# ViT tower in raw Bass (patch embedding, windowed attention, top-2 MoE of LSTM experts): the sync engine's waits when it stores transposed router weights and masks to DRAM scratch

A Trainium2 kernel in raw Bass, reviewed for correctness before it was run.

## The reference

~~~python
import numpy as np
import jax
import jax.numpy as jnp
def _softmax(x, axis=-1):
    return jax.nn.softmax(x, axis=axis)
def _gelu(x):
    return jax.nn.gelu(x, approximate=True)
def _silu(x):
    return jax.nn.silu(x)
def _sigmoid(x):
    return jax.nn.sigmoid(x)
def _layernorm(x, axis=-1, eps=1e-05):
    m = jnp.mean(x, axis=axis, keepdims=True)
    v = jnp.var(x, axis=axis, keepdims=True)
    return (x - m) / jnp.sqrt(v + eps)
def _scatter_add(tgt, idx, src, axis=0):
    return tgt.at[idx].add(src)
def _segment_sum(src, seg, n):
    return jax.ops.segment_sum(src, seg, n)
kernel_name = 'mk_vit_tower_d1_tok_img512_r4_8607b3'
def setup_inputs(seed: int=0):
    np.random.seed(seed)
    _w = jnp.asarray
    def _rec_inputs():
        import jax
        import jax.numpy as jnp
        _rk = jax.random.key(seed)
        x = -0.000356955 + 1 * jax.random.normal(jax.random.fold_in(_rk, 1), (128, 3, 64, 64), jnp.float32)
        return x
    x = _rec_inputs()
    def _L0_tok_setup():
        import jax, jax.numpy as jnp
        import numpy as np
        key = jax.random.key(seed)
        k1, k2, k3 = jax.random.split(key, 3)
        B, C, H, W = (128, 3, 224, 224)
        E, p = (128, 16)
        K = C * p * p
        img = jax.random.normal(k1, (B, C, H, W), dtype=jnp.float32)
        w = jax.random.normal(k2, (E, K), dtype=jnp.float32) * (1.0 / np.sqrt(K))
        b = jax.random.normal(k3, (E,), dtype=jnp.float32)
        return {'img': img, 'w': w, 'b': b, 'patch_size': p}
    _L0_tok_all = _L0_tok_setup()
    _L0_tok_in = {k: v for k, v in _L0_tok_all.items() if k in ('w', 'b')}
    del _L0_tok_all
    def _L0_attn_setup():
        import jax, jax.numpy as jnp
        import numpy as np
        NUM_HEADS = 8
        WINDOW_SIZES = (9, 17)
        key = jax.random.key(seed)
        k1, k2, k3 = jax.random.split(key, 3)
        B, N, C = (2, 512, 128)
        x = jax.random.normal(k1, (B, N, C), dtype=jnp.float32)
        qkv_w = jax.random.normal(k2, (3 * C, C), dtype=jnp.float32) * C ** (-0.5)
        proj_w = jax.random.normal(k3, (C, C), dtype=jnp.float32) * C ** (-0.5)
        proj_b = jnp.zeros((C,), dtype=jnp.float32)
        return {'x': x, 'qkv_w': qkv_w, 'proj_w': proj_w, 'proj_b': proj_b}
    _L0_attn_all = _L0_attn_setup()
    _L0_attn_in = {k: v for k, v in _L0_attn_all.items() if k in ('qkv_w', 'proj_w', 'proj_b')}
    del _L0_attn_all
    def _L0_ffn_setup():
        import jax, jax.numpy as jnp
        import numpy as np
        S, B, I, O, H, E, K = (128, 32, 128, 128, 128, 8, 2)
        def _expert(x_seq, Wi, Wh, b, Wo, bo):
            Bsz = x_seq.shape[1]
            Hd = Wh.shape[0]
            def step(carry, xt):
                h, c = carry
                gates = xt @ Wi + h @ Wh + b
                i_, f_, g_, o_ = jnp.split(gates, 4, axis=-1)
                c = jax.nn.sigmoid(f_) * c + jax.nn.sigmoid(i_) * jnp.tanh(g_)
                h = jax.nn.sigmoid(o_) * jnp.tanh(c)
                return ((h, c), h @ Wo + bo)
            init = (jnp.zeros((Bsz, Hd), x_seq.dtype), jnp.zeros((Bsz, Hd), x_seq.dtype))
            _, ys = jax.lax.scan(step, init, x_seq)
            return ys
        key = jax.random.key(seed)
        ks = jax.random.split(key, 6)
        s = 0.02
        return {'x': jax.random.normal(ks[0], (S, B, I), dtype=jnp.float32), 'router_w': jax.random.normal(ks[1], (I, E), dtype=jnp.float32) * s, 'router_b': jnp.zeros((E,), dtype=jnp.float32), 'Wi': jax.random.normal(ks[2], (E, I, 4 * H), dtype=jnp.float32) * s, 'Wh': jax.random.normal(ks[3], (E, H, 4 * H), dtype=jnp.float32) * s, 'b': jnp.zeros((E, 4 * H), dtype=jnp.float32), 'Wo': jax.random.normal(ks[4], (E, H, O), dtype=jnp.float32) * s, 'bo': jnp.zeros((E, O), dtype=jnp.float32)}
    _L0_ffn_all = _L0_ffn_setup()
    _L0_ffn_in = {k: v for k, v in _L0_ffn_all.items() if k in ('router_w', 'router_b', 'Wi', 'Wh', 'b', 'Wo', 'bo')}
    del _L0_ffn_all
    return {'x': x, 'L0_tok_w': _L0_tok_in['w'], 'L0_tok_b': _L0_tok_in['b'], 'L0_attn_qkv_w': _L0_attn_in['qkv_w'], 'L0_attn_proj_w': _L0_attn_in['proj_w'], 'L0_attn_proj_b': _L0_attn_in['proj_b'], 'L0_ffn_router_w': _L0_ffn_in['router_w'], 'L0_ffn_router_b': _L0_ffn_in['router_b'], 'L0_ffn_Wi': _L0_ffn_in['Wi'], 'L0_ffn_Wh': _L0_ffn_in['Wh'], 'L0_ffn_b': _L0_ffn_in['b'], 'L0_ffn_Wo': _L0_ffn_in['Wo'], 'L0_ffn_bo': _L0_ffn_in['bo']}
def reference(x, L0_tok_w, L0_tok_b, L0_attn_qkv_w, L0_attn_proj_w, L0_attn_proj_b, L0_ffn_router_w, L0_ffn_router_b, L0_ffn_Wi, L0_ffn_Wh, L0_ffn_b, L0_ffn_Wo, L0_ffn_bo):
    import jax
    import jax.numpy as jnp
    def _L0_tok_ref(img, w, b, patch_size):
        import jax, jax.numpy as jnp
        import numpy as np
        B, C, H, W = img.shape
        p = patch_size
        Hp, Wp = (H // p, W // p)
        S = Hp * Wp
        patches = img.reshape(B, C, Hp, p, Wp, p)
        patches = patches.transpose(0, 2, 4, 1, 3, 5).reshape(B, S, C * p * p)
        out = jnp.einsum('bsk,ek->bse', patches, w) + b
        return out
    def _L0_attn_ref(x, qkv_w, proj_w, proj_b):
        import jax, jax.numpy as jnp
        import numpy as np
        NUM_HEADS = 8
        WINDOW_SIZES = (9, 17)
        B, N, C = x.shape
        H = NUM_HEADS
        D = C // H
        qkv = (x @ qkv_w.T).reshape(B, N, 3, H, D)
        q = qkv[:, :, 0].transpose(0, 2, 1, 3)
        k = qkv[:, :, 1].transpose(0, 2, 1, 3)
        v = qkv[:, :, 2].transpose(0, 2, 1, 3)
        scale = D ** (-0.5)
        scores = jnp.einsum('bhnd,bhmd->bhnm', q, k) * scale
        idx = jnp.arange(N)
        dist = jnp.abs(idx[:, None] - idx[None, :])
        max_neg = -jnp.finfo(scores.dtype).max
        out = jnp.zeros_like(q)
        for ws in WINDOW_SIZES:
            mask = dist <= ws // 2
            masked = jnp.where(mask[None, None], scores, max_neg)
            attn = jax.nn.softmax(masked, axis=-1)
            out = out + jnp.einsum('bhnm,bhmd->bhnd', attn, v)
        out = out / len(WINDOW_SIZES)
        out = out.transpose(0, 2, 1, 3).reshape(B, N, C)
        return out @ proj_w.T + proj_b
    def _L0_ffn_ref(x, router_w, router_b, Wi, Wh, b, Wo, bo):
        import jax, jax.numpy as jnp
        import numpy as np
        S, B, I, O, H, E, K = (128, 32, 128, 128, 128, 8, 2)
        def _expert(x_seq, Wi, Wh, b, Wo, bo):
            Bsz = x_seq.shape[1]
            Hd = Wh.shape[0]
            def step(carry, xt):
                h, c = carry
                gates = xt @ Wi + h @ Wh + b
                i_, f_, g_, o_ = jnp.split(gates, 4, axis=-1)
                c = jax.nn.sigmoid(f_) * c + jax.nn.sigmoid(i_) * jnp.tanh(g_)
                h = jax.nn.sigmoid(o_) * jnp.tanh(c)
                return ((h, c), h @ Wo + bo)
            init = (jnp.zeros((Bsz, Hd), x_seq.dtype), jnp.zeros((Bsz, Hd), x_seq.dtype))
            _, ys = jax.lax.scan(step, init, x_seq)
            return ys
        S_, B_, I_ = x.shape
        N = S_ * B_
        flat_x = x.reshape(N, I_)
        logits = flat_x @ router_w + router_b
        top_vals, top_idx = jax.lax.top_k(logits, K)
        rw = jax.nn.softmax(top_vals, axis=1)
        mask = (top_idx.T[:, None, :] == jnp.arange(E)[None, :, None]).astype(x.dtype)
        expert_x = (mask[..., None] * flat_x[None, None]).reshape(K, E, S_, B_, I_)
        run_e = jax.vmap(_expert, in_axes=(0, 0, 0, 0, 0, 0))
        run_ke = jax.vmap(run_e, in_axes=(0, None, None, None, None, None))
        out = run_ke(expert_x, Wi, Wh, b, Wo, bo)
        out = out.reshape(K, E, N, -1)
        y = jnp.einsum('ken,nk,keno->no', mask, rw, out)
        return y.reshape(S_, B_, -1)
    h = _L0_tok_ref(x, L0_tok_w, L0_tok_b, 16)
    h = h + _L0_attn_ref(_layernorm(h, axis=-1), L0_attn_qkv_w, L0_attn_proj_w, L0_attn_proj_b)
    h = h + _L0_ffn_ref(_layernorm(h, axis=-1), L0_ffn_router_w, L0_ffn_router_b, L0_ffn_Wi, L0_ffn_Wh, L0_ffn_b, L0_ffn_Wo, L0_ffn_bo)
    return h
_drawn_inputs = setup_inputs
def setup_inputs(seed=0):
    import zlib
    import numpy as np
    out = dict(_drawn_inputs(seed))
    spreads = {'L0_attn_proj_b': (0.0, 0.1),
     'L0_ffn_router_b': (0.0, 0.293),
     'L0_ffn_b': (0.0, 0.8),
     'L0_ffn_bo': (0.0, 0.1)}
    factors = {'L0_ffn_Wi': 8.0, 'L0_ffn_Wh': 8.0, 'L0_ffn_Wo': 6.974}
    for name, (base, spread) in spreads.items():
        noise = np.random.default_rng([zlib.crc32(name.encode()), seed]).standard_normal(out[name].shape)
        drawn = base * np.exp(spread * noise) if base else spread * noise
        out[name] = jnp.asarray(drawn.astype(out[name].dtype))
    for name, factor in factors.items():
        out[name] = (out[name] * factor).astype(out[name].dtype)
    return out
~~~

## The kernel before

This version read memory that it had not written, or went out of bounds:

~~~text
RuntimeError: Attempt to read data for sbuf tensor ckT (id: 20) accessed memory that's uninitialized
~~~

~~~python
from contextlib import ExitStack
import concourse.bass as bass
from concourse import mybir
ALU = mybir.AluOpType
ACT = mybir.ActivationFunctionType
AX_X = mybir.AxisListType.X
F32 = mybir.dt.float32
I32 = mybir.dt.int32
P = 128
IMAGES = 128
PATCHES = 16
TOKENS = IMAGES * PATCHES
KCH = 6
HEADS, DH = 8, 16
EXPERTS, TOPK = 8, 2
GATES = 4 * P
ROW_TILES = 4
SUPER = ROW_TILES * P
NSUPER = TOKENS // SUPER
STREAMS = 2
ROUNDS = NSUPER // STREAMS
LN_EPS = 1e-5
RSQRT_GUESS = float(0x5F3759DF)
NEWTON = 3
BIG = 3.0e38
SEQ = EXPERTS * TOPK * PATCHES
HALF = SEQ // 2
UNROLL = 4
BODIES = IMAGES // UNROLL
C_IDENT = 0
C_BAND = 128
C_OWN = 160
C_RANK = 166
C_COLS = 174
def vit_moe_lstm_kernel(nc, patches, tok_w, tok_b, qkv_w, proj_w, proj_b, router_w, router_b,
                        w_in, w_hid, gate_b, w_out, out_b, consts, out):
    with ExitStack() as ctx:
        def sb(name, shape, dt=F32):
            return ctx.enter_context(nc.sbuf_tensor(name, shape, dt))
        def sem(name):
            return ctx.enter_context(nc.semaphore(name))
        quads = [ctx.enter_context(nc.psum_tensor(f"quad{z}", [P, 4, 512], F32)) for z in range(2)]
        gate_bank = [[quads[0][:, 2 * g + par, :] for par in range(2)] for g in range(2)]
        turned = [quads[1][:, g, :] for g in range(2)]
        cst = sb("cst", [P, C_COLS])
        ident = cst[:, C_IDENT:C_IDENT + P]
        tokw = sb("tokw", [P, KCH, P])
        tokb = sb("tokb", [P, 1])
        qkvw = sb("qkvw", [P, 3, P])
        projw = sb("projw", [P, P])
        projb = sb("projb", [P, P])
        rw_sb = sb("rw_sb", [P, EXPERTS])
        rb_sb = sb("rb_sb", [P, EXPERTS])
        wi = sb("wi", [P, EXPERTS, GATES])
        wh = sb("wh", [P, EXPERTS, GATES])
        wo = sb("wo", [P, EXPERTS, P])
        bo2 = sb("bo2", [2 * EXPERTS, P])
        h2 = sb("h2", [P, NSUPER * ROW_TILES, P])
        xT = sb("xT", [P, TOKENS])
        ckT = sb("ckT", [2 * SEQ // PATCHES, TOKENS])
        mix = sb("mix", [P, EXPERTS, TOKENS])
        w0 = sb("w0", [P, EXPERTS, GATES // 2])
        sizes = {"pt": KCH * SUPER, "hT": SUPER, "h1": SUPER, "xn": SUPER, "xnT": SUPER, "qT": SUPER,
                 "kx": 2 * SUPER, "vt": SUPER, "s_a": SUPER, "s_b": SUPER, "s_e": SUPER, "s_p": SUPER,
                 "axT": 2 * SUPER, "oT": SUPER}
        work = sb("work", [P, sum(sizes.values())])
        B = []
        for flat in (work[:, :], mix[:, :, :].rearrange("p e n -> p (e n)")):
            at, one = 0, {}
            for name, size in sizes.items():
                one[name] = flat[:, at:at + size]
                at += size
            one["pt"] = one["pt"].rearrange("p (c n) -> p c n", c=KCH)
            for name in ("h1", "xn", "vt"):
                one[name + "_f"] = one[name]
                one[name] = one[name].rearrange("p (t c) -> p t c", c=P)
            one["ax"] = one["kx"]
            one["kx"] = one["kx"].rearrange("p (h n) -> p h n", h=2)
            B.append(one)
        st = sb("st", [P, STREAMS, 8, 32])
        sti = sb("sti", [P, STREAMS, ROW_TILES], I32)
        bn = sb("bn", [P, STREAMS, ROW_TILES, 6])
        lg = sb("lg", [P, STREAMS, 6, ROW_TILES, EXPERTS])
        ck = sb("ck", [P, STREAMS, ROW_TILES, P])
        xm = sb("xm", [P, 2, SEQ])
        hs = sb("hs", [P, 2, SEQ])
        gt = sb("gt", [P, 2, 6 * P])
        prod = sb("prod", [P, 2, 2 * P])
        thc = sb("thc", [P, 2, P])
        hc = sb("hc", [P, SEQ])
        mst = sb("mst", [P, 2, 2 * SEQ])
        cst_s = work[:, 4 * SUPER:4 * SUPER + 4 * SEQ].rearrange("p (h n) -> p h n", h=2)
        yT = [work[:, z * SUPER:(z + 1) * SUPER] for z in range(2)]
        scr_c = nc.dram_tensor("scr_c", [IMAGES, 16, PATCHES], F32).ap()
        scr_m = nc.dram_tensor("scr_m", [IMAGES, 16, PATCHES], F32).ap()
        names = """const_in w_small_in w_big_in w_out_in w0_in bias_in shift_ready w_ready scr_stored
            wprep xm_ready hc_done mixed ones_ready tiles_open dve_done""".split()
        S = {n: sem(n) for n in names}
        names = """patches_in embedded hT_ready h1_tr h1_ready xn_ready xn_tr xnT_ready qkv_ready q_copied v_copied
            kx_ready scores_ready split_ready shifted exp_ready axT_ready heads_ready oT_ready proj_ready h2_ready
            xn2_ready xn2_tr xn2T_ready router_ready gap_ready gexp_ready ck_ready ck_tr ckT_ready
            gates_ready t_ready c_ready tr_ready thc_ready h_ready m_in c_in prod_ready
            yT_psum yT_ready y_tr y_ready y_out""".split()
        pair = {n: [sem(f"{n}{z}") for z in range(2)] for n in names}
        block = ctx.enter_context(nc.Block())
        patches_v = patches.rearrange("(c p) n -> p c n", p=P)
        out_v = out.rearrange("(t p) c -> p t c", p=P)
        @block.sync
        def _(sp):
            def load_patches(z, i):
                sp.dma_start(B[z]["pt"], patches_v[:, :, bass.ds((i * STREAMS + z) * SUPER, SUPER)]
                             ).then_inc(pair["patches_in"][z], 16)
            sp.dma_start(tokw[:, :, :], tok_w.rearrange("(c p) n -> p c n", p=P)).then_inc(S["w_small_in"], 16)
            load_patches(0, 0)
            sp.dma_start(tokb[:, :], tok_b).then_inc(S["w_small_in"], 16)
            sp.dma_start(cst[:, :], consts).then_inc(S["const_in"], 16)
            load_patches(1, 0)
            sp.dma_start(qkvw[:, :, :], qkv_w.rearrange("p (t n) -> p t n", t=3)).then_inc(S["w_small_in"], 16)
            sp.dma_start(projw[:, :], proj_w).then_inc(S["w_small_in"], 16)
            sp.dma_start(projb[:, :], proj_b.partition_broadcast(P)).then_inc(S["w_small_in"], 16)
            sp.dma_start(rw_sb[:, :], router_w).then_inc(S["w_small_in"], 16)
            sp.dma_start(rb_sb[:, :], router_b.partition_broadcast(P)).then_inc(S["w_small_in"], 16)
            sp.dma_start(wi[:, :, :], w_in.rearrange("e p n -> p e n")).then_inc(S["w_big_in"], 16)
            sp.dma_start(w0[:, :, :], w_in[:, 0, 0:GATES // 2].partition_broadcast(P)).then_inc(S["w0_in"], 16)
            sp.dma_start(wh[:, :, :], w_hid.rearrange("e p n -> p e n")).then_inc(S["w_big_in"], 16)
            sp.dma_start(wo[:, :, :], w_out.rearrange("e p n -> p e n")).then_inc(S["w_out_in"], 16)
            sp.dma_start(bo2[:, :], out_b).then_inc(S["w_out_in"], 16)
            for z in range(STREAMS):
                sp.wait_ge(pair["embedded"][z], 1)
                load_patches(z, 1)
            sp.wait_ge(S["shift_ready"], 1)
            sp.dma_start(w0[:, :, :], w_in[:, 0, GATES // 2:].partition_broadcast(P)).then_inc(S["w0_in"], 16)
            sp.wait_ge(S["shift_ready"], 2)
            sp.dma_start(wi[0:1, :, :], gate_b.rearrange("e n -> (e n)").partition_broadcast(1)
                         .rearrange("o (e n) -> o e n", e=EXPERTS)).then_inc(S["bias_in"], 16)
            with sp.Fori(0, ROUNDS) as i:
                for z in range(STREAMS):
                    n = i * STREAMS + z
                    sp.wait_ge(pair["ckT_ready"][z], i + 1)
                    for r, scr in ((0, scr_c), (16, scr_m)):
                        sp.dma_start(scr[bass.ds(n * 32, 32), :, :].rearrange("s k b -> k s b"),
                                     ckT[r:r + 16, bass.ds(n * SUPER, SUPER)].rearrange("k (s b) -> k s b", b=PATCHES)
                                     ).then_inc(S["scr_stored"], 16)
            sp.wait_ge(S["scr_stored"], 32 * NSUPER)
            def load_masks(j, half):
                src = scr_m[bass.ds(j * UNROLL + 2 * half, 2), :, :].rearrange("s k b -> (s k b)")
                sp.dma_start(mst[1:P, half, :], src.partition_broadcast(P - 1)).then_inc(pair["m_in"][half], 16)
            def load_weights(j, half):
                src = scr_c[bass.ds(j * UNROLL + 2 * half, 2), :, :].rearrange("s k b -> (s k b)")
                sp.dma_start(cst_s[:, half, :], src.partition_broadcast(P)).then_inc(pair["c_in"][half], 16)
            for half in range(2):
                load_masks(0, half)
                load_weights(0, half)
            with sp.Fori(0, BODIES - 1) as j:
                sp.wait_ge(S["xm_ready"], j * UNROLL + 2)
                load_masks(j + 1, 0)
                sp.wait_ge(S["xm_ready"], j * UNROLL + 4)
                load_masks(j + 1, 1)
                sp.wait_ge(S["hc_done"], j * UNROLL + 2 + 2)
                load_weights(j + 1, 0)
                sp.wait_ge(S["hc_done"], j * UNROLL + 4 + 2)
                load_weights(j + 1, 1)
            with sp.Fori(0, ROUNDS) as w:
                for z in range(2):
                    sp.wait_ge(pair["y_ready"][z], w + 2)
                    rows = bass.ds((w * 2 + z) * ROW_TILES, ROW_TILES)
                    sp.dma_start(out_v[:, rows, :], h2[:, rows, :]).then_inc(pair["y_out"][z], 16)
            for z in range(2):
                sp.wait_ge(pair["y_out"][z], 16 * ROUNDS)
        @block.tensor
        def _(pe):
            def tiles(z, bank):
                return [quads[z][:, bank, t * P:(t + 1) * P] for t in range(ROW_TILES)]
            def turn_rows(z, bank, rows, ready):
                for t in range(ROW_TILES):
                    m = pe.transpose(tiles(z, bank)[t], rows[t], ident)
                m.then_inc(pair[ready][z], 1)
            pe.wait_ge(S["w_small_in"], 16 * 7)
            pe.wait_ge(S["const_in"], 16)
            with pe.Fori(0, ROUNDS) as i:
                for z in range(STREAMS):
                    pe.wait_ge(pair["patches_in"][z], (i + 1) * 16)
                    pe.wait_ge(pair["ckT_ready"][z], i + 1)
                    for c in range(KCH):
                        m = pe.matmul(quads[z][:, 0, :], tokw[:, c, :], B[z]["pt"][:, c, :],
                                      start=c == 0, stop=c == KCH - 1)
                    m.then_inc(pair["embedded"][z], 1)
                for z in range(STREAMS):
                    pe.wait_ge(pair["hT_ready"][z], i + 1)
                    turn_rows(z, 1, [B[z]["hT"][:, t * P:(t + 1) * P] for t in range(ROW_TILES)], "h1_tr")
                for z in range(STREAMS):
                    pe.wait_ge(pair["xn_ready"][z], i + 1)
                    turn_rows(z, 2, [B[z]["xn"][:, t, :] for t in range(ROW_TILES)], "xn_tr")
                for z in range(STREAMS):
                    xnT = B[z]["xnT"]
                    pe.wait_ge(pair["xnT_ready"][z], i + 1)
                    pe.matmul(quads[z][:, 0, :], qkvw[:, 0, :], xnT, start=True, stop=True)
                    pe.matmul(quads[z][:, 1, :], qkvw[:, 1, :], xnT, start=True, stop=True)
                    for t in range(ROW_TILES):
                        m = pe.matmul(tiles(z, 3)[t], xnT[:, t * P:(t + 1) * P], qkvw[:, 2, :], start=True, stop=True)
                    m.then_inc(pair["qkv_ready"][z], 1)
                for z in range(STREAMS):
                    qT, kx = B[z]["qT"], B[z]["kx"]
                    pe.wait_ge(pair["q_copied"][z], i + 1)
                    pe.wait_ge(pair["v_copied"][z], i + 1)
                    pe.wait_ge(pair["kx_ready"][z], i + 1)
                    pe.sem_inc(S["tiles_open"])
                    for t in range(ROW_TILES):
                        for c in range(4):
                            for j in range(4):
                                tok = slice(t * P + 32 * j, t * P + 32 * j + 32)
                                m = pe.matmul(quads[z][32 * j:32 * j + 32, c, t * 64:(t + 1) * 64],
                                              qT[32 * c:32 * c + 32, tok], kx[32 * c:32 * c + 32, :, tok],
                                              start=True, stop=True)
                    m.then_inc(pair["scores_ready"][z], 1)
                for z in range(STREAMS):
                    vt, axT = B[z]["vt"], B[z]["axT"].rearrange("p (r q) -> p r q", q=32)
                    pe.wait_ge(pair["axT_ready"][z], i + 1)
                    pe.sem_inc(S["tiles_open"])
                    for t in range(ROW_TILES):
                        for j in range(4):
                            for c in range(4):
                                b0 = c * 8 + t * 2
                                m = pe.matmul(quads[z][32 * c:32 * c + 32, j, t * 64:(t + 1) * 64],
                                              vt[32 * j:32 * j + 32, t, 32 * c:32 * c + 32],
                                              axT[32 * j:32 * j + 32, b0:b0 + 2, :], start=True, stop=True)
                    m.then_inc(pair["heads_ready"][z], 1)
                for z in range(STREAMS):
                    pe.wait_ge(pair["oT_ready"][z], i + 1)
                    for t in range(ROW_TILES):
                        m = pe.matmul(tiles(z, 0)[t], B[z]["oT"][:, t * P:(t + 1) * P], projw[:, :],
                                      start=True, stop=True)
                    m.then_inc(pair["proj_ready"][z], 1)
                for z in range(STREAMS):
                    pe.wait_ge(pair["xn2_ready"][z], i + 1)
                    turn_rows(z, 1, [B[z]["xn"][:, t, :] for t in range(ROW_TILES)], "xn2_tr")
                for z in range(STREAMS):
                    pe.wait_ge(pair["xn2T_ready"][z], i + 1)
                    for t in range(ROW_TILES):
                        m = pe.matmul(quads[z][:, 2, t * EXPERTS:(t + 1) * EXPERTS],
                                      B[z]["xnT"][:, t * P:(t + 1) * P], rw_sb[:, :], start=True, stop=True)
                    m.then_inc(pair["router_ready"][z], 1)
                for z in range(STREAMS):
                    pe.wait_ge(pair["ck_ready"][z], i + 1)
                    turn_rows(z, 3, [ck[:, z, t, :] for t in range(ROW_TILES)], "ck_tr")
            def gates(g, par):
                return gate_bank[g][par]
            def from_inputs(g, s, par):
                pe.wait_ge(S["xm_ready"], s + 1)
                for q in range(4):
                    e = 4 * g + q
                    pe.matmul(gates(g, par)[32 * q:32 * q + 32], xm[:, par, 32 * e:32 * e + 32], wi[:, e, :],
                              start=True, stop=False)
            def from_hidden(g, s, par):
                pe.wait_ge(pair["h_ready"][g], s + 1)
                for q in range(4):
                    e = 4 * g + q
                    m = pe.matmul(gates(g, par)[32 * q:32 * q + 32], hs[:, 1 - par, 32 * e:32 * e + 32],
                                  wh[:, e, :], start=False, stop=True)
                m.then_inc(pair["gates_ready"][g], 1)
            def turn(g, s):
                pe.wait_ge(pair["t_ready"][g], s + 1)
                pe.transpose(turned[g][:, 0:P], gt[:, g, 3 * P:4 * P], ident)
                pe.wait_ge(pair["c_ready"][g], s + 1)
                pe.transpose(turned[g][:, P:2 * P], gt[:, g, 4 * P:5 * P], ident).then_inc(pair["tr_ready"][g], 1)
            pe.wait_ge(S["w_ready"], 3)
            pe.wait_ge(S["wprep"], 4)
            for z in range(STREAMS):
                pe.wait_ge(pair["ckT_ready"][z], ROUNDS + 1)
            from_inputs(0, 0, 0)
            from_inputs(1, 0, 0)
            from_hidden(0, 0, 0)
            def steps(base, last):
                for u in range(UNROLL):
                    s, par = base + u, u % 2
                    end = last and u == UNROLL - 1
                    if not end:
                        from_inputs(0, s + 1, 1 - par)
                    from_hidden(1, s, par)
                    turn(0, s)
                    if not end:
                        from_inputs(1, s + 1, 1 - par)
                        from_hidden(0, s + 1, 1 - par)
                    turn(1, s)
            with pe.Fori(0, BODIES - 1) as j:
                steps(j * UNROLL, False)
            steps((BODIES - 1) * UNROLL, True)
            pe.wait_ge(pair["y_ready"][0], 1)
            pe.wait_ge(pair["y_ready"][1], 1)
            with pe.Fori(0, ROUNDS) as w:
                for z in range(2):
                    window = bass.ds((w * 2 + z) * SUPER, SUPER)
                    for e in range(EXPERTS):
                        pe.matmul(quads[0][:, z, :], wo[:, e, :], mix[:, e, window], start=e == 0, stop=False)
                    pe.matmul(quads[0][:, z, :], bo2[:, :], ckT[0:2 * EXPERTS, window],
                              start=False, stop=True).then_inc(pair["yT_psum"][z], 1)
                for z in range(2):
                    pe.wait_ge(pair["yT_ready"][z], w + 1)
                    pe.wait_ge(pair["y_ready"][z], w + 1)
                    for t in range(ROW_TILES):
                        m = pe.transpose(quads[1][:, z, t * P:(t + 1) * P], yT[z][:, t * P:(t + 1) * P], ident)
                    m.then_inc(pair["y_tr"][z], 1)
        @block.scalar
        def _(act):
            def copy(z, i, after, dst, bank, ready):
                act.wait_ge(pair[after][z], i + 1)
                act.activation(dst, quads[z][:, bank, :], ACT.Copy).then_inc(pair[ready][z], 1)
            def own_head(z, dst, src, n, scale=C_OWN):
                return act.activation(dst, src, ACT.Identity, scale=cst[:, scale + n:scale + n + 1])
            act.wait_ge(S["w_small_in"], 16 * 7)
            act.wait_ge(S["const_in"], 16)
            with act.Fori(0, ROUNDS) as i:
                for z in range(STREAMS):
                    act.wait_ge(pair["embedded"][z], i + 1)
                    act.activation(B[z]["hT"], quads[z][:, 0, :], ACT.Identity, bias=tokb[:, 0:1]
                                   ).then_inc(pair["hT_ready"][z], 1)
                for z in range(STREAMS):
                    copy(z, i, "h1_tr", B[z]["h1_f"], 1, "h1_ready")
                for z in range(STREAMS):
                    copy(z, i, "xn_tr", B[z]["xnT"], 2, "xnT_ready")
                for z in range(STREAMS):
                    act.wait_ge(pair["qkv_ready"][z], i + 1)
                    own_head(z, B[z]["kx"][:, 0, :], quads[z][:, 1, :], 0)
                    own_head(z, B[z]["kx"][:, 1, :], quads[z][:, 1, :], 1).then_inc(pair["kx_ready"][z], 1)
                    copy(z, i, "qkv_ready", B[z]["qT"], 0, "q_copied")
                    copy(z, i, "qkv_ready", B[z]["vt_f"], 3, "v_copied")
                for z in range(STREAMS):
                    act.wait_ge(pair["scores_ready"][z], i + 1)
                    s_all = quads[z][:, :, 0:256].rearrange("p c (r i k) -> p c r i k", i=2, k=PATCHES)
                    for n, dst in enumerate(("s_b", "s_e")):
                        ins = own_head(z, B[z][dst].rearrange("p (c r k) -> p c r k", c=4, k=PATCHES),
                                       s_all[:, :, :, n, :], n + 2)
                    ins.then_inc(pair["split_ready"][z], 1)
                for w in range(2):
                    for z in range(STREAMS):
                        act.wait_ge(pair["shifted"][z], i * 2 + (w + 1))
                        act.activation(B[z]["s_e"], B[z]["s_b"], ACT.Exp).then_inc(pair["exp_ready"][z], 1)
                for z in range(STREAMS):
                    act.wait_ge(pair["h2_ready"][z], i + 1)
                    act.activation(h2[:, bass.ds((i * STREAMS + z) * ROW_TILES, ROW_TILES), :], B[z]["h1"], ACT.Copy)
                    copy(z, i, "xn2_tr", B[z]["xnT"], 1, "xn2T_ready")
                    act.wait_ge(pair["xn2T_ready"][z], i + 1)
                    act.activation(xT[:, bass.ds((i * STREAMS + z) * SUPER, SUPER)], B[z]["xnT"], ACT.Copy
                                   ).then_inc(S["ones_ready"], 1)
                for z in range(STREAMS):
                    act.wait_ge(pair["gap_ready"][z], i + 1)
                    act.activation(st[:, z, 7, 0:4], st[:, z, 6, 0:4], ACT.Exp).then_inc(pair["gexp_ready"][z], 1)
                for z in range(STREAMS):
                    act.wait_ge(pair["ck_tr"][z], i + 1)
                    act.activation(ckT[:, bass.ds((i * STREAMS + z) * SUPER, SUPER)], quads[z][0:32, 3, :], ACT.Copy
                                   ).then_inc(pair["ckT_ready"][z], 1)
            def gate_tanh(g, s, par):
                act.wait_ge(pair["gates_ready"][g], s + 1)
                act.activation(gt[:, g, 0:GATES], gate_bank[g][par], ACT.Tanh).then_inc(pair["t_ready"][g], 1)
            def cell_tanh(g, s):
                act.wait_ge(pair["tr_ready"][g], s + 1)
                act.activation(thc[:, g, :], turned[g][:, P:2 * P], ACT.Tanh, scale=0.5
                               ).then_inc(pair["thc_ready"][g], 1)
            gate_tanh(0, 0, 0)
            def steps(base, last):
                for u in range(UNROLL):
                    s, par = base + u, u % 2
                    cell_tanh(0, s)
                    gate_tanh(1, s, par)
                    cell_tanh(1, s)
                    if not (last and u == UNROLL - 1):
                        gate_tanh(0, s + 1, 1 - par)
            with act.Fori(0, BODIES - 1) as j:
                steps(j * UNROLL, False)
            steps((BODIES - 1) * UNROLL, True)
            with act.Fori(0, ROUNDS) as w:
                for z in range(2):
                    act.wait_ge(pair["yT_psum"][z], w + 1)
                    act.activation(yT[z], quads[0][:, z, :], ACT.Copy).then_inc(pair["yT_ready"][z], 1)
        @block.vector
        def _(dve):
            for z in range(STREAMS):
                dve.memset(ck[:, z, :, :], 0.0).then_inc(pair["ckT_ready"][z], 1)
            for z in range(STREAMS):
                dve.wait_ge(pair["ckT_ready"][z], 1)
            LINKS = 180
            dve.wait_ge(S["const_in"], 16)
            dve.wait_ge(S["w_small_in"], 16 * 7)
            with dve.Fori(0, ROUNDS) as i:
                count, last = [0], [None, None]
                def both(op, after=None, times=(1, 1), ready=None):
                    for z in range(STREAMS):
                        if last[z] is not None:
                            done, per_round, n = last[z]
                            dve.wait_ge(done, i * per_round + n)
                        if after is not None:
                            dve.wait_ge(pair[after][z], i * times[0] + times[1])
                        ins = op(z)
                        if ready is not None:
                            last[z] = (pair[ready][z], times[0], times[1])
                            ins.then_inc(pair[ready][z], 1)
                        else:
                            count[0] += 1
                            last[z] = (S["dve_done"], LINKS, count[0])
                            ins.then_inc(S["dve_done"], 1)
                def tt(out, a, b, op):
                    return dve.tensor_tensor(out, a, b, op)
                def ts(out, a, s1, s2, op0, op1=None):
                    if op1 is None:
                        return dve.tensor_scalar(out, a, s1, None, op0)
                    return dve.tensor_scalar(out, a, s1, s2, op0, op1)
                def stt(out, a, s1, b, op0, op1):
                    return dve.scalar_tensor_tensor(out=out, in0=a, scalar=s1, in1=b, op0=op0, op1=op1)
                def small(z, n, width=ROW_TILES):
                    return st[:, z, n, 0:width]
                def layernorm(src, after, ready):
                    for t in range(ROW_TILES):
                        both(lambda z: dve.bn_stats(bn[:, z, t, :], B[z][src][:, t, :]), after if t == 0 else None)
                    even, odd = (lambda z: bn[:, z, :, 1]), (lambda z: bn[:, z, :, 4])
                    both(lambda z: tt(small(z, 0), even(z), odd(z), ALU.add))
                    both(lambda z: tt(small(z, 1), even(z), odd(z), ALU.subtract))
                    both(lambda z: tt(small(z, 2), bn[:, z, :, 2], bn[:, z, :, 5], ALU.add))
                    both(lambda z: ts(small(z, 2), small(z, 2), 1.0 / P, LN_EPS, ALU.mult, ALU.add))
                    both(lambda z: stt(small(z, 1), small(z, 1), 0.25, small(z, 1), ALU.mult, ALU.mult))
                    both(lambda z: ts(small(z, 0), small(z, 0), 0.5, None, ALU.mult))
                    both(lambda z: tt(small(z, 3), small(z, 1), small(z, 2), ALU.add))
                    both(lambda z: ts(sti[:, z, :], small(z, 3).bitcast(I32), 1, None, ALU.logical_shift_right))
                    both(lambda z: ts(small(z, 4).bitcast(I32), sti[:, z, :], -1.0, RSQRT_GUESS, ALU.mult, ALU.add))
                    for _ in range(NEWTON):
                        both(lambda z: stt(small(z, 5), small(z, 4), -0.5, small(z, 4), ALU.mult, ALU.mult))
                        both(lambda z: tt(small(z, 5), small(z, 5), small(z, 3), ALU.mult))
                        both(lambda z: stt(small(z, 4), small(z, 5), 1.5, small(z, 4), ALU.add, ALU.mult))
                    for t in range(ROW_TILES):
                        both(lambda z: ts(B[z]["xn"][:, t, :], B[z][src][:, t, :], st[:, z, 0, t:t + 1],
                                          st[:, z, 4, t:t + 1], ALU.subtract, ALU.mult),
                             ready=ready if t == ROW_TILES - 1 else None)
                def keys(a):
                    return a.rearrange("p (r k) -> p r k", k=PATCHES)
                def per_row(z, n):
                    return small(z, n, 32).unsqueeze(2).to_broadcast([P, 32, PATCHES])
                def own_col(n):
                    return cst[:, C_OWN + n:C_OWN + n + 1]
                layernorm("h1", "h1_ready", "xn_ready")
                both(lambda z: tt(B[z]["h1"], B[z]["h1"], projb[:, :].unsqueeze(1).to_broadcast([P, ROW_TILES, P]),
                                  ALU.add))
                both(lambda z: tt(B[z]["s_a"], B[z]["s_b"], B[z]["s_e"], ALU.add), "split_ready")
                for w in range(2):
                    band = cst[:, C_BAND + w * PATCHES:C_BAND + (w + 1) * PATCHES] \
                        .unsqueeze(1).to_broadcast([P, 32, PATCHES])
                    both(lambda z: tt(keys(B[z]["s_b"]), keys(B[z]["s_a"]), band, ALU.add))
                    both(lambda z: dve.tensor_reduce(small(z, 0, 32), keys(B[z]["s_b"]), AX_X, ALU.max))
                    both(lambda z: tt(keys(B[z]["s_b"]), keys(B[z]["s_b"]), per_row(z, 0), ALU.subtract),
                         None, (2, w + 1), "shifted")
                    both(lambda z: dve.tensor_reduce(small(z, 1, 32), keys(B[z]["s_e"]), AX_X, ALU.add),
                         "exp_ready", (2, w + 1))
                    both(lambda z: dve.reciprocal(small(z, 2, 32), small(z, 1, 32)))
                    dst = "s_p" if w == 0 else "s_e"
                    both(lambda z: tt(keys(B[z][dst]), keys(B[z]["s_e"]), per_row(z, 2), ALU.mult))
                both(lambda z: tt(B[z]["s_p"], B[z]["s_p"], B[z]["s_e"], ALU.add))
                for h in range(2):
                    both(lambda z: ts(B[z]["ax"].rearrange("p (r k) -> p r k", k=32)
                                      [:, :, h * PATCHES:(h + 1) * PATCHES], keys(B[z]["s_p"]), own_col(2 + h),
                                      None, ALU.mult))
                both(lambda z: dve.transpose(B[z]["axT"], B[z]["ax"]), ready="axT_ready")
                for j in range(4):
                    def parts(z):
                        return (quads[z][:, j, 0:256].rearrange("p (t h q) -> p t h q", t=4, h=2),
                                B[z]["oT"].rearrange("p (t j q) -> p t j q", t=4, j=4)[:, :, j, :])
                    both(lambda z: ts(parts(z)[1], parts(z)[0][:, :, 0, :], own_col(4), None, ALU.mult),
                         "heads_ready" if j == 0 else None)
                    both(lambda z: stt(parts(z)[1], parts(z)[0][:, :, 1, :], own_col(5), parts(z)[1],
                                       ALU.mult, ALU.add), ready="oT_ready" if j == 3 else None)
                both(lambda z: tt(B[z]["h1_f"], B[z]["h1_f"], quads[z][:, 0, :], ALU.add), "proj_ready",
                     ready="h2_ready")
                layernorm("h1", "h2_ready", "xn2_ready")
                rank = cst[:, C_RANK:C_RANK + EXPERTS].unsqueeze(1).to_broadcast([P, ROW_TILES, EXPERTS])
                router_bias = rb_sb[:, :].unsqueeze(1).to_broadcast([P, ROW_TILES, EXPERTS])
                LOGITS, SCORE, FIRST, SECOND, REST, EQUAL = range(6)
                def cols(z, n):
                    return small(z, n).unsqueeze(2).to_broadcast([P, ROW_TILES, EXPERTS])
                both(lambda z: tt(lg[:, z, LOGITS], quads[z][:, 2, 0:32].rearrange("p (t e) -> p t e", e=EXPERTS),
                                  router_bias, ALU.add), "router_ready")
                for n, (src, hot) in enumerate(((LOGITS, FIRST), (REST, SECOND))):
                    both(lambda z: dve.tensor_reduce(small(z, n), lg[:, z, src], AX_X, ALU.max))
                    both(lambda z: tt(lg[:, z, EQUAL], lg[:, z, src], cols(z, n), ALU.is_equal))
                    both(lambda z: tt(lg[:, z, SCORE], lg[:, z, EQUAL], rank, ALU.mult))
                    both(lambda z: dve.tensor_reduce(small(z, 2), lg[:, z, SCORE], AX_X, ALU.max))
                    both(lambda z: tt(lg[:, z, hot], lg[:, z, SCORE], cols(z, 2), ALU.is_equal))
                    if n == 0:
                        both(lambda z: stt(lg[:, z, REST], lg[:, z, FIRST], -BIG, lg[:, z, LOGITS],
                                           ALU.mult, ALU.add))
                both(lambda z: tt(small(z, 6), small(z, 1), small(z, 0), ALU.subtract), ready="gap_ready")
                both(lambda z: ts(small(z, 3), small(z, 7), 1.0, None, ALU.add), "gexp_ready")
                both(lambda z: dve.reciprocal(small(z, 4), small(z, 3)))
                both(lambda z: tt(small(z, 5), small(z, 7), small(z, 4), ALU.mult))
                for k, hot in enumerate((FIRST, SECOND)):
                    def choice(z, rows):
                        return ck[:, z, :, rows:rows + 16].rearrange("p t (e k) -> p t e k", k=2)[:, :, :, k]
                    both(lambda z: stt(choice(z, 0), lg[:, z, hot], 0.5, cols(z, 4 + k), ALU.mult, ALU.mult))
                    both(lambda z: dve.tensor_copy(choice(z, 16), lg[:, z, hot]), ready="ck_ready" if k else None)
                assert count[0] == LINKS, count[0]
            dve.memset(gt[:, :, 4 * P:], 0.0).then_inc(S["w_ready"], 1)
            dve.memset(hs[:, :, 0:HALF], 0.0).then_inc(pair["h_ready"][0], 1)
            dve.memset(hs[:, :, HALF:], 0.0).then_inc(pair["h_ready"][1], 1)
            def cell_update(g, s):
                dve.wait_ge(pair["t_ready"][g], s + 1)
                dve.scalar_tensor_tensor(out=prod[:, g, :].rearrange("p (a u) -> p a u", u=P),
                                         in0=gt[:, g, 0:2 * P].rearrange("p (a u) -> p a u", u=P), scalar=1.0,
                                         in1=gt[:, g, 2 * P:].rearrange("p (a u) -> p a u", a=2)[:, :, 0:P],
                                         op0=ALU.add, op1=ALU.mult).then_inc(pair["prod_ready"][g], 1)
                dve.wait_ge(pair["prod_ready"][g], s + 1)
                dve.scalar_tensor_tensor(out=gt[:, g, 4 * P:5 * P], in0=prod[:, g, P:], scalar=0.5,
                                         in1=prod[:, g, 0:P], op0=ALU.mult, op1=ALU.add
                                         ).then_inc(pair["c_ready"][g], 1)
            def hidden(g, s, par):
                dve.wait_ge(pair["thc_ready"][g], s + 1)
                dve.wait_ge(S["hc_done"], s + 1)
                dve.scalar_tensor_tensor(out=hs[:, par, g * HALF:(g + 1) * HALF], in0=turned[g][:, 0:P], scalar=1.0,
                                         in1=thc[:, g, :], op0=ALU.add, op1=ALU.mult
                                         ).then_inc(pair["h_ready"][g], 1)
            cell_update(0, 0)
            def steps(base, last):
                for u in range(UNROLL):
                    s, par = base + u, u % 2
                    hidden(0, s, par)
                    cell_update(1, s)
                    hidden(1, s, par)
                    if not (last and u == UNROLL - 1):
                        cell_update(0, s + 1)
            with dve.Fori(0, BODIES - 1) as j:
                steps(j * UNROLL, False)
            steps((BODIES - 1) * UNROLL, True)
            with dve.Fori(0, ROUNDS) as w:
                for z in range(2):
                    dve.wait_ge(pair["y_tr"][z], w + 1)
                    rows = h2[:, bass.ds((w * 2 + z) * ROW_TILES, ROW_TILES), :]
                    dve.tensor_tensor(rows, quads[1][:, z, :].rearrange("p (t c) -> p t c", c=P), rows, ALU.add
                                      ).then_inc(pair["y_ready"][z], 1)
        @block.gpsimd
        def _(pool):
            pool.memset(hc[:, 0:P], 0.0).then_inc(S["hc_done"], 2)
            pool.memset(hc[:, P:], 0.0).then_inc(S["mixed"], 1)
            pool.memset(mst[0:1, :, :], 1.0).then_inc(S["ones_ready"], 1)
            pool.wait_ge(S["w_big_in"], 32)
            for half in range(2):
                cols = wi[:, :, half * GATES // 2:(half + 1) * GATES // 2]
                pool.wait_ge(S["w0_in"], 16 * (half + 1))
                pool.tensor_tensor(cols, cols, w0[:, :, :], ALU.subtract).then_inc(S["shift_ready"], 1)
                if half == 0:
                    pool.tensor_scalar(wh[:, :, 0:2 * P], wh[:, :, 0:2 * P], 0.25, None, ALU.mult
                                       ).then_inc(S["wprep"], 1)
                    pool.tensor_scalar(wh[:, :, 2 * P:3 * P], wh[:, :, 2 * P:3 * P], 0.5, None, ALU.mult
                                       ).then_inc(S["wprep"], 1)
            pool.tensor_scalar(wh[:, :, 3 * P:], wh[:, :, 3 * P:], 0.25, None, ALU.mult).then_inc(S["wprep"], 1)
            pool.wait_ge(S["w_out_in"], 32)
            pool.tensor_scalar(bo2[:, :], bo2[:, :], 2.0, None, ALU.mult).then_inc(S["wprep"], 1)
            pool.wait_ge(S["bias_in"], 16)
            pool.tensor_scalar(wi[:, :, 0:2 * P], wi[:, :, 0:2 * P], 0.5, None, ALU.mult).then_inc(S["w_ready"], 1)
            pool.tensor_scalar(wi[:, :, 3 * P:], wi[:, :, 3 * P:], 0.5, None, ALU.mult).then_inc(S["w_ready"], 1)
            pool.wait_ge(S["ones_ready"], 1 + NSUPER)
            pool.memset(xT[0:1, :], 1.0).then_inc(S["ones_ready"], 1)
            pool.wait_ge(S["ones_ready"], 2 + NSUPER)
            def masked_input(s, par, half, in_half, count):
                pool.wait_ge(pair["m_in"][half], count)
                x_s = xT[:, bass.ds(s * PATCHES, PATCHES)].unsqueeze(1).to_broadcast([P, 16, PATCHES])
                pool.tensor_tensor(xm[:, par, :].rearrange("p (k b) -> p k b", b=PATCHES), x_s,
                                   mst[:, half, in_half * SEQ:(in_half + 1) * SEQ]
                                   .rearrange("p (k b) -> p k b", b=PATCHES), ALU.mult).then_inc(S["xm_ready"], 1)
            def weighted_state(s, par, half, in_half, count):
                pool.wait_ge(pair["h_ready"][0], s + 2)
                pool.wait_ge(pair["h_ready"][1], s + 2)
                pool.wait_ge(pair["c_in"][half], count)
                pool.wait_ge(S["mixed"], s + 1)
                pool.tensor_tensor(hc[:, :], hs[:, par, :], cst_s[:, half, in_half * SEQ:(in_half + 1) * SEQ],
                                   ALU.mult).then_inc(S["hc_done"], 1)
                pool.wait_ge(S["hc_done"], s + 1 + 2)
                by_choice = hc[:, :].rearrange("p (e k b) -> p e k b", k=2, b=PATCHES)
                pool.tensor_tensor(mix[:, :, bass.ds(s * PATCHES, PATCHES)], by_choice[:, :, 0, :],
                                   by_choice[:, :, 1, :], ALU.add).then_inc(S["mixed"], 1)
            masked_input(0, 0, 0, 0, 16)
            masked_input(1, 1, 0, 1, 16)
            def steps(j, last):
                for u in range(UNROLL):
                    s, par = j * UNROLL + u, u % 2
                    if u < 2 or not last:
                        pool.wait_ge(pair["gates_ready"][1], s + 1)
                        masked_input(s + 2, par, (u // 2 + 1) % 2, par, j * 16 + (16 if u < 2 else 32))
                    weighted_state(s, par, u // 2, par, j * 16 + 16)
            with pool.Fori(0, BODIES - 1) as j:
                steps(j, False)
            steps(BODIES - 1, True)
            pool.wait_ge(S["mixed"], IMAGES + 1)
            for z in range(2):
                pool.memset(hc[:, :], 0.0).then_inc(pair["y_ready"][z], 1)
def kernel(x, L0_tok_w, L0_tok_b, L0_attn_qkv_w, L0_attn_proj_w, L0_attn_proj_b, L0_ffn_router_w,
           L0_ffn_router_b, L0_ffn_Wi, L0_ffn_Wh, L0_ffn_b, L0_ffn_Wo, L0_ffn_bo):
    import numpy as _np
    import concourse.bacc as _bacc
    from concourse import mybir as _mybir
    from concourse.bass_utils import run_bass_kernel_spmd as _run
    consts = _np.zeros((P, C_COLS), _np.float32)
    consts[:, C_IDENT:C_IDENT + P] = _np.eye(P, dtype=_np.float32)
    q = _np.arange(P)[:, None] % PATCHES
    k = _np.arange(PATCHES)[None, :]
    for w, size in enumerate((9, 17)):
        consts[:, C_BAND + w * PATCHES:C_BAND + (w + 1) * PATCHES] = _np.where(abs(q - k) <= size // 2, 0.0, -BIG)
    odd = (_np.arange(P) // PATCHES) % 2
    for n, scale in enumerate((DH ** -0.5, 1.0, 0.5)):
        consts[:, C_OWN + 2 * n] = (1 - odd) * scale
        consts[:, C_OWN + 2 * n + 1] = odd * scale
    consts[:, C_RANK:C_RANK + EXPERTS] = EXPERTS - _np.arange(EXPERTS)
    a = _np.asarray
    side = 4
    patches = a(x).reshape(IMAGES, 3, side, 16, side, 16).transpose(1, 3, 5, 0, 2, 4).reshape(KCH * P, TOKENS)
    laid = [
        ("patches", patches),
        ("tok_w", a(L0_tok_w).T),
        ("tok_b", a(L0_tok_b).reshape(P, 1)),
        ("qkv_w", a(L0_attn_qkv_w).T),
        ("proj_w", a(L0_attn_proj_w).T),
        ("proj_b", a(L0_attn_proj_b)),
        ("router_w", a(L0_ffn_router_w)),
        ("router_b", a(L0_ffn_router_b)),
        ("w_in", a(L0_ffn_Wi)),
        ("w_hid", a(L0_ffn_Wh)),
        ("gate_b", a(L0_ffn_b)),
        ("w_out", a(L0_ffn_Wo)),
        ("out_b", a(L0_ffn_bo).repeat(TOPK, axis=0)),
        ("consts", consts),
    ]
    nc = _bacc.Bacc("TRN2", target_bir_lowering=False, num_devices=1)
    arrays, args = {}, []
    for name, arr in laid:
        arr = _np.ascontiguousarray(arr)
        arrays[f"in_{name}_dram"] = arr
        args.append(nc.dram_tensor(f"in_{name}_dram", arr.shape, _mybir.dt.from_np(arr.dtype),
                                   kind="ExternalInput").ap())
    args.append(nc.dram_tensor("out_dram", (TOKENS, P), _mybir.dt.float32, kind="ExternalOutput").ap())
    vit_moe_lstm_kernel(nc, *args)
    r = _run(nc, [arrays], core_ids=[0])
    return r.results[0]["out_dram"].reshape(IMAGES, PATCHES, P)
~~~

## The change

The kernel runs patch embedding, banded attention and routing in two rounds of two interleaved 512-token streams. It then steps sixteen (expert, choice) LSTMs over 128 images and mixes and projects the results. Each stream's router weights and masks are transposed into `ckT` and stored to `scr_c` and `scr_m`, so that later DMAs can broadcast them over partitions. `ckT_ready` starts at 1 because the memset of `ck` increments it, so the change makes the store of round `i` wait for `i + 2`, the count that ScalarE's copy of that round produces.

~~~diff
--- before.py
+++ after.py
@@ -135,9 +135,9 @@
                          .rearrange("o (e n) -> o e n", e=EXPERTS)).then_inc(S["bias_in"], 16)
             with sp.Fori(0, ROUNDS) as i:
                 for z in range(STREAMS):
                     n = i * STREAMS + z
-                    sp.wait_ge(pair["ckT_ready"][z], i + 1)
+                    sp.wait_ge(pair["ckT_ready"][z], i + 2)
                     for r, scr in ((0, scr_c), (16, scr_m)):
                         sp.dma_start(scr[bass.ds(n * 32, 32), :, :].rearrange("s k b -> k s b"),
                                      ckT[r:r + 16, bass.ds(n * SUPER, SUPER)].rearrange("k (s b) -> k s b", b=PATCHES)
                                      ).then_inc(S["scr_stored"], 16)
~~~

## The check

The check is the build for the chip, then a run in the instruction-level simulator with its race detector on. The run must end, and the outputs must be finite and agree with the reference within bounds. The ways it can end:

A. it passes
B. a data race: two accesses to the same memory (SBUF, PSUM or DRAM) that nothing orders, a PSUM bank conflict among them
C. a semaphore race: a wait that different increments can meet, or an increment or clear that is not ordered with a wait and can change what the wait sees
D. deadlock or hang: instructions wait on each other for ever, whether the build finds the cycle, the simulator stops, or the run times out
E. NaN or inf turns up in an output or on the way
F. wrong values: finite, but they differ from the reference by more than the check allows
G. a read of memory that was never written or still holds another tile's data, or an access out of bounds
H. the build refuses the kernel: no space, an operand or instruction that the hardware rules do not allow, or a check of the builder such as low-precision accumulation
I. the chip stops the program with an error

## The review, before the run

**Changed wait.** `ckT_ready[z]` gets 1 from `dve.memset(ck[:, z, :, :], 0.0)` and 1 per round from ScalarE's copy into `ckT`, so it takes the values 1, 2, 3. SP now waits for 2 and 3, and each store follows the copy of its own columns. The maximum of 3 is reached, so the wait cannot hang. PE's `i + 1` (previous round finished) and `ROUNDS + 1` fit the same count. `scr_stored` reaches 2·4·16 = 128 = `32 * NSUPER`.

**SP order.** Patch reloads wait on `embedded`, then `w0` and the bias wait on `shift_ready` 1 and 2. Nothing in phase 1 depends on SP after the reloads. No cycle found.

**Other seeded semaphores.**
- `h_ready` is seeded with 1. PE waits `s + 1`, Pool `s + 2`. Safe.
- `hc_done` is seeded with 2. `hidden(s)` waits `s + 1`, which means weighted state s−2 has read that half of `hs`. SP's `j*4+4` and `j*4+6` release the right half of `cst_s`.
- `mixed` ends at 129 = `IMAGES + 1`.
- `y_ready` takes 1, 2, 3. PE waits 1, 2 and SP waits 2, 3.
- `ones_ready` is 1 + 4, then 6. `w_ready` is 2 + 1 and `wprep` is 4. Each is waited at its full sum.

**DVE chain.** One round has 25 + 1 + 1 + 10 + 1 + 2 + 7 + 25 + 1 + 11 + 3 + 3 = 90 counted calls of `both`. Two streams give 180 = `LINKS`.

**PSUM.**
- Tiled score matmuls use row tile c with bank c, and head matmuls use row tile j with bank j. Two row tiles therefore never share a bank and quadrant.
- Gate groups open with `start=True` in separate quadrants of a bank and accumulate later, which the Trainium skill's PSUM page allows.
- `from_inputs(0, s+1)` reuses the bank of s−1, after PE has already waited `t_ready` for s−1.
- `turned[g]` is rewritten only after `h_ready` shows that its readers are done.

**Buffer reuse.**
- `cst_s` occupies `work[2048:3072]`, the old `pt`. SP has waited for all of `scr_stored` first.
- `mix` doubles as stream 1's work area. Its first write follows `h_ready`, which follows PE's `ROUNDS + 1` waits.
- `xm[par]` is rewritten after `gates_ready[1] >= s+1`, when both `from_inputs` of step s are done.
- Mask DMAs for body j+1 wait `xm_ready` 4j+2 and 4j+4, matching the images of each half.

**Uninitialised reads.** The four stores cover all 128 images of both scratch tensors. Row 0 of `mst` and of `xT` is set to 1. `gt[4P:]`, `hs` and `ck` are zeroed, and `mix` is filled by 128 steps.

**Space.** About 211,400 bytes per partition against about 208 KiB. Only a wait constant changed, and the earlier version already built.

**Numerics.** The masked score stays near −3e38, which is finite. Storing 2h and 2c matches the 0.25, 0.5 and 0.5 scales. Subtracting row 0 of `wi` is valid because layernorm rows sum to zero, and that row then carries the bias. The router's 0.5 cancels the doubled h, and `bo2` is doubled to match. Three Newton steps suffice.

**Same-engine order.** Dependent VectorE operations wait on a semaphore, and even Pool's overwrite of `hc` waits on `mixed`. Some writes carry no increment (the first `kx` copy, the `h2` copy). They rely on a later increment from the same engine, which is sound for an in-order engine.

**Least trusted place.** At the end, `for z in range(2): pool.memset(hc[:, :], 0.0).then_inc(pair["y_ready"][z], 1)` writes the same bytes twice with no wait between. It is the one overlapping same-engine pair outside PE with no semaphore, whereas the opening memsets use disjoint halves of `hc`. Each Pool core writes its own partitions in order and nobody reads `hc` afterwards, so it is harmless in effect. A detector that also demands a wait between two writes of one engine would report it.

Chances: A 0.62, B 0.22, C 0.04, D 0.03, E 0.01, F 0.04, G 0.02, H 0.01, I 0.01.

Forecast: A.

## The result

The version failed with a data race.

~~~text
RaceCondition: Single-core race (core 0)
WRITE(hc) without proper synchronization with prior op WRITE(hc) which is Pool instruction #402, but this WRITE is only synchronized with Pool instructions through #401.
Prior Instruction I-2318 :  PL Memset wait:S[mixed]>=129 out=[dt.float32@hc_set:[[256, 128], [1, 256]]] mode=Const constant=0  update:S[y_ready0]++1
Current Instruction I-2319 :  PL Memset out=[dt.float32@hc_set:[[256, 128], [1, 256]]] mode=Const constant=0  update:S[y_ready1]++1
~~~

## The repair

A later version passed the same check. Against the failing version:

~~~diff
--- before.py
+++ after.py
@@ -586,7 +586,7 @@
             steps(BODIES - 1, True)
             pool.wait_ge(S["mixed"], IMAGES + 1)
             for z in range(2):
-                pool.memset(hc[:, :], 0.0).then_inc(pair["y_ready"][z], 1)
+                pool.memset(hc[:, z * P:(z + 1) * P], 0.0).then_inc(pair["y_ready"][z], 1)
 def kernel(x, L0_tok_w, L0_tok_b, L0_attn_qkv_w, L0_attn_proj_w, L0_attn_proj_b, L0_ffn_router_w,
            L0_ffn_router_b, L0_ffn_Wi, L0_ffn_Wh, L0_ffn_b, L0_ffn_Wo, L0_ffn_bo):
     import numpy as _np
~~~

## Why

**The lines.** At the end of the Pool program:

`pool.wait_ge(S["mixed"], IMAGES + 1)`
`for z in range(2):`
`    pool.memset(hc[:, :], 0.0).then_inc(pair["y_ready"][z], 1)`

The loop emits two memsets over the same bytes, all 128 partitions and all 256 columns of `hc` (`SEQ` is 8·2·16 = 256). They serve as carriers for one increment each, of `y_ready0` and `y_ready1`. Both increments are single and needed, but the two writes overlap completely.

**How the message comes about.** `mixed` gets 1 from the opening `pool.memset(hc[:, P:], 0.0)` and one increment from each of the 128 calls of `weighted_state`, so it ends at 129. The tool prints that wait on the first memset: `wait:S[mixed]>=129`. The increment that reaches 129 belongs to the last addition into `mix`, which is the Pool instruction directly before the loop. The wait therefore shows that this addition, and the Pool instructions before it, finished.

The second memset is printed with no wait. The first memset increments only `y_ready0`, and Pool never waits on either `y_ready`. Nothing records that the first write finished before the second begins. This fits the tool's words: the prior write is `Pool instruction #402`, and the current one is `only synchronized with Pool instructions through #401`. Program order on one engine did not count as ordering, and it did not matter that both writes print `constant=0`.

**The repair.** The only changed line is the memset, now `hc[:, z * P:(z + 1) * P]`. The first writes columns 0 to 127 and the second 128 to 255, so no byte is written twice and no ordering is needed. The earlier access of both halves, the last addition's read of `hc`, is still covered by the wait on `mixed`. The two `y_ready` increments are unchanged. This removes the overlap itself; it does not hide it. The opening memsets, `hc[:, 0:P]` and `hc[:, P:]`, have the same form.

A wait on `pair["y_ready"][0]` between the two original memsets should also order them (not run).

**What is unrelated.** The changed SP wait, `i + 2` on `ckT_ready`, plays no part in the race. It fits the counts 1, 2, 3 of that semaphore, and the uninitialised read of `ckT` did not return. The memset loop is the same in the version before the change, whose run stopped at the `ckT` read.

**What is not settled.** Counting Pool's memset, scalar and tensor instructions over all trips gives 3 + 9 + 2 + 126 + 256 = 396 before the first final memset. The tool's number is 402, so it counts on some other basis. That #401 is the last addition rests on the wait, not on the numbering.

## On a chip

By the code, only the checker objects: both writes store zero, nothing reads `hc` afterwards, and both increments come after the wait on `mixed`. The Trainium skill's GPSIMD Engine Reference says that consecutive Pool instructions are no barrier between cores, but that each core serves its own partitions, so here even a core that runs ahead writes only zeros to its own part. No run on a chip is shown.

## The review in hindsight

The review found the exact place and named the cause, but forecast A. It quoted the two memsets, noted the missing wait, contrasted them with the opening memsets on disjoint halves, and added: "A detector that also demands a wait between two writes of one engine would report it."

The remark "so it is harmless in effect" holds for the bytes, as the section above says; the step that went wrong was letting it carry the forecast. The check runs with a race detector on, so the question was whether anything orders the two overlapping writes, not whether the final bytes could differ. The review took it as likelier than not that the detector would accept in-order execution on one engine, and no line it quoted supports that.

The code pointed the other way. Inside `weighted_state`, Pool waits on its own semaphores twice: `pool.wait_ge(S["mixed"], s + 1)` before overwriting `hc`, and `pool.wait_ge(S["hc_done"], s + 1 + 2)` before reading it back. The review itself observed that "even Pool's overwrite of `hc` waits on `mixed`" and that the last pair was the one exception outside PE. In a kernel that orders its other overlapping accesses outside PE through semaphores, that exception deserved the forecast, not a chance of 0.22.

The rest of the review agrees with the later pass, which changed only this line.

## What to carry to other kernels

When an instruction is there only to carry a semaphore increment, check the bytes it writes as strictly as real data: two such writes of one engine outside PE to one region need a wait on the first one's completion or an explicit drain between them, or disjoint ranges. The race detector in this run did not take Pool program order as ordering, nor excuse two writes of the same constant. After the first failure in a run is fixed, reread the code that runs later, because the earlier stop may have hidden a fault there.
